# Reordered first FFN product: hi passes of two chunks ahead of the lo passes, with the matching y split and w1 load queues

A Trainium2 kernel in raw Bass, reviewed for correctness before it was run.

## The reference

~~~python
import numpy as np
import jax
import jax.numpy as jnp
def _softmax(x, axis=-1):
    return jax.nn.softmax(x, axis=axis)
def _gelu(x):
    return jax.nn.gelu(x, approximate=True)
def _silu(x):
    return jax.nn.silu(x)
def _sigmoid(x):
    return jax.nn.sigmoid(x)
def _layernorm(x, axis=-1, eps=1e-05):
    m = jnp.mean(x, axis=axis, keepdims=True)
    v = jnp.var(x, axis=axis, keepdims=True)
    return (x - m) / jnp.sqrt(v + eps)
def _scatter_add(tgt, idx, src, axis=0):
    return tgt.at[idx].add(src)
def _segment_sum(src, seg, n):
    return jax.ops.segment_sum(src, seg, n)
kernel_name = 'mk_adaln_ffn_d1_seqx_r4_63485c'
def setup_inputs(seed: int=0):
    np.random.seed(seed)
    _w = jnp.asarray
    def _rec_inputs():
        import jax
        import jax.numpy as jnp
        _rk = jax.random.key(seed)
        x = -7.109e-05 + 0.9999 * jax.random.normal(jax.random.fold_in(_rk, 1), (64, 64, 512), jnp.float32)
        _lenS = 64 - jax.random.randint(jax.random.fold_in(_rk, 7), (64,), 0, max(1, 64 // 4) + 1, jnp.int32)
        _lenS2 = 64 - jax.random.randint(jax.random.fold_in(_rk, 8), (64,), 0, max(1, 64 // 4) + 1, jnp.int32)
        itok_B_1_198 = jax.random.randint(jax.random.fold_in(_rk, 11), (64,), 1, 199, jnp.int32)
        return (x, itok_B_1_198)
    x, itok_B_1_198 = _rec_inputs()
    def _L0_cond_setup():
        import jax, jax.numpy as jnp
        import numpy as np
        B, C, T = (128, 64, 512)
        S, D = (200, 64)
        key = jax.random.key(seed)
        k1, k2, k3 = jax.random.split(key, 3)
        x = jax.random.normal(k1, (B, C, T), dtype=jnp.float32)
        conditions = jax.random.randint(k2, (B,), 0, S, dtype=jnp.int64)
        weights = jax.random.normal(k3, (S, C, D), dtype=jnp.float32) / jnp.sqrt(jnp.float32(C))
        return {'x': x, 'conditions': conditions, 'weights': weights}
    _L0_cond_all = _L0_cond_setup()
    _L0_cond_in = {k: v for k, v in _L0_cond_all.items() if k in ('weights',)}
    del _L0_cond_all
    def _L0_ffn_setup():
        import jax, jax.numpy as jnp
        import numpy as np
        TOP_K = 2
        key = jax.random.key(seed)
        ks = jax.random.split(key, 5)
        B, S, D, INTER, E = (4, 512, 512, 512, 8)
        x = jax.random.normal(ks[0], (B, S, D), dtype=jnp.float32)
        w1 = jax.random.normal(ks[1], (INTER, D), dtype=jnp.float32) * (1.0 / np.sqrt(D))
        w3 = jax.random.normal(ks[2], (INTER, INTER), dtype=jnp.float32) * (1.0 / np.sqrt(INTER))
        w2 = jax.random.normal(ks[3], (D, INTER), dtype=jnp.float32) * (1.0 / np.sqrt(INTER))
        wr = jax.random.normal(ks[4], (E, D), dtype=jnp.float32) * (1.0 / np.sqrt(D))
        return {'x': x, 'w1': w1, 'w3': w3, 'w2': w2, 'wr': wr}
    _L0_ffn_all = _L0_ffn_setup()
    _L0_ffn_in = {k: v for k, v in _L0_ffn_all.items() if k in ('w1', 'w3', 'w2', 'wr')}
    del _L0_ffn_all
    return {'x': x, 'itok_B_1_198': itok_B_1_198, 'L0_cond_weights': _L0_cond_in['weights'], 'L0_ffn_w1': _L0_ffn_in['w1'], 'L0_ffn_w3': _L0_ffn_in['w3'], 'L0_ffn_w2': _L0_ffn_in['w2'], 'L0_ffn_wr': _L0_ffn_in['wr']}
def reference(x, itok_B_1_198, L0_cond_weights, L0_ffn_w1, L0_ffn_w3, L0_ffn_w2, L0_ffn_wr):
    import jax
    import jax.numpy as jnp
    def _L0_cond_ref(x, conditions, weights):
        import jax, jax.numpy as jnp
        import numpy as np
        B, C, T = (128, 64, 512)
        S, D = (200, 64)
        w = weights[conditions]
        return jnp.einsum('bct,bcd->bdt', x, w)
    def _L0_ffn_ref(x, w1, w3, w2, wr):
        import jax, jax.numpy as jnp
        import numpy as np
        TOP_K = 2
        B, S, D = x.shape
        xr = x.reshape(-1, D)
        route_probs = jax.nn.softmax(xr @ wr.T, axis=-1)
        routes_k, indices_k = jax.lax.top_k(route_probs, TOP_K)
        gates = routes_k / jnp.sum(routes_k, axis=-1, keepdims=True)
        h = jax.nn.silu(xr @ w1.T)
        h = jax.nn.silu(h @ w3.T)
        h = h @ w2.T
        out = jnp.zeros_like(xr)
        for k in range(TOP_K):
            out = out.at[indices_k[:, k]].add(gates[:, k:k + 1] * h)
        return out.reshape(B, S, D)
    x = x + _L0_ffn_ref(_L0_cond_ref(x, itok_B_1_198, L0_cond_weights), L0_ffn_w1, L0_ffn_w3, L0_ffn_w2, L0_ffn_wr)
    return x
_drawn_inputs = setup_inputs
def setup_inputs(seed=0):
    import zlib
    import numpy as np
    out = dict(_drawn_inputs(seed))
    spreads = {}
    factors = {}
    for name, (base, spread) in spreads.items():
        noise = np.random.default_rng([zlib.crc32(name.encode()), seed]).standard_normal(out[name].shape)
        drawn = base * np.exp(spread * noise) if base else spread * noise
        out[name] = jnp.asarray(drawn.astype(out[name].dtype))
    for name, factor in factors.items():
        out[name] = (out[name] * factor).astype(out[name].dtype)
    return out
~~~

## The kernel before

This version passed the check below.

~~~python
from contextlib import ExitStack
import concourse.bass as bass
import numpy as np
from concourse import mybir
F32 = mybir.dt.float32
F32R = mybir.dt.float32r
I32 = mybir.dt.int32
ALU = mybir.AluOpType
ACT = mybir.ActivationFunctionType
AX_X = mybir.AxisListType.X
P = 128
QUAD = 32
FFN_BANKS = 3
def adaln_ffn(nc, x, cond, cond_w, w1T, w3T, w2T, wrT, ident, rank, out):
    B, C, T = x.shape
    NCOND, _, D = cond_w.shape
    E = rank.shape[1]
    KT = T // P
    BLK = 512
    NBLK = B * D // BLK
    NB = BLK // D
    NPAIR = NB // 2
    CH = BLK // P
    assert C == D == P // 2 and T == BLK and KT == CH == P // QUAD and B * D % BLK == 0
    x_blk = x.rearrange("b c t -> (b c) t").rearrange("(n j p) t -> n p j t", p=P, j=NPAIR)
    out_rows = out.rearrange("b c t -> (b c) t")
    out_blk = out_rows.rearrange("(n j p) t -> n p j t", p=P, j=NPAIR)
    with ExitStack() as ctx:
        def sb(name, shape, dt=F32):
            return ctx.enter_context(nc.sbuf_tensor(name, shape, dt))
        def sem(name):
            return ctx.enter_context(nc.semaphore(name))
        w1_raw, w3_raw, w2_raw = (sb(f"w{i}_raw", [P, KT, T]) for i in (1, 3, 2))
        w1_hi, w1_lo, w3_hi, w3_lo = (sb(n, [P, KT, T], F32R) for n in ("w1_hi", "w1_lo", "w3_hi", "w3_lo"))
        wr_sb = sb("wr_sb", [P, KT, QUAD])
        ident_sb = sb("ident_sb", [P, P])
        rank_sb = sb("rank_sb", [P, CH, E])
        cond_sb = sb("cond_sb", [1, B], I32)
        cond_neg = sb("cond_neg", [1, B], I32)
        cond_wrap = sb("cond_wrap", [1, B], I32)
        cond_idx = sb("cond_idx", [1, B], I32)
        x_sb = sb("x_sb", [P, NPAIR, T])
        wc_sb = sb("wc_sb", [P, NPAIR, P])
        y = sb("y", [P, KT, BLK])
        y_hi, y_lo = sb("y_hi", [P, KT, BLK], F32R), sb("y_lo", [P, KT, BLK], F32R)
        h1 = sb("h1", [P, KT, BLK])
        h1_hi, h1_lo = sb("h1_hi", [P, KT, BLK], F32R), sb("h1_lo", [P, KT, BLK], F32R)
        h2 = sb("h2", [P, CH, T])
        lpart = sb("lpart", [P, BLK])
        logits = sb("logits", [P, CH, E])
        top = sb("top", [P, CH])
        shifted = sb("shifted", [P, CH, E])
        expd = sb("expd", [P, CH, E])
        denom = sb("denom", [P, CH])
        rdenom = sb("rdenom", [P, CH])
        prob = sb("prob", [P, CH, E])
        best1, best2, pick1, pick2 = (sb(n, [P, CH]) for n in ("best1", "best2", "pick1", "pick2"))
        cand1, cand2, hot1, hot2 = (sb(n, [P, CH, E]) for n in ("cand1", "cand2", "hot1", "hot2"))
        rest = sb("rest", [P, CH, E])
        both = sb("both", [P, CH, E])
        kept = sb("kept", [P, CH, E])
        gsum, rgsum = sb("gsum", [P, CH]), sb("rgsum", [P, CH])
        gates = sb("gates", [P, CH, QUAD])
        s_sb = sb("s_sb", [P, T])
        sT_sb = sb("sT_sb", [P, KT, QUAD])
        x8 = sb("x8", [P, P])
        o8 = sb("o8", [P, P])
        def bank(name):
            return ctx.enter_context(nc.psum_tensor(name, [P, 512], F32))
        y_ps = [bank(f"y_ps{k}") for k in range(KT)]
        ffn_ps = [bank(f"ffn_ps{i}") for i in range(FFN_BANKS)]
        s_ps = bank("s_ps")
        lpart_ps = y_ps[0]
        turned_ps = y_ps[1]
        sT_ps = y_ps[2]
        o8_ps = y_ps[3]
        def quadrants(bank_):
            return bank_[:].rearrange("p (c q r) -> p c r q", c=CH, q=CH)[:, :, 0:E, :]
        def first_rows(q):
            return slice(q * QUAD, q * QUAD + E)
        cond_loaded, cond_step, cond_ready = sem("cond_loaded"), sem("cond_step"), sem("cond_ready")
        x_loaded, wc_loaded = sem("x_loaded"), sem("wc_loaded")
        wc_first = [sem(f"wc_first{j}") for j in range(NPAIR)]
        w1_loaded = [sem(f"w1_loaded{k}") for k in range(KT)]
        w3_loaded, w2_loaded = sem("w3_loaded"), sem("w2_loaded")
        consts_loaded, x8_zeroed, x8_loaded, stored = sem("consts_loaded"), sem("x8_zeroed"), sem("x8_loaded"), sem("stored")
        w1_hi_ready, w1_lo_ready = sem("w1_hi_ready"), sem("w1_lo_ready")
        w3_hi_ready, w3_lo_ready = sem("w3_hi_ready"), sem("w3_lo_ready")
        zeroed, wc_zeroed, s_zeroed = sem("zeroed"), sem("wc_zeroed"), sem("s_zeroed")
        y_done, y_copied = sem("y_done"), sem("y_copied")
        y_hi_ready, y_lo_ready = sem("y_hi_ready"), sem("y_lo_ready")
        ffn_done, ffn_read = sem("ffn_done"), sem("ffn_read")
        h1_hi_ready, h1_lo_ready = sem("h1_hi_ready"), sem("h1_lo_ready")
        lpart_done, lpart_copied, logits_done = sem("lpart_done"), sem("lpart_copied"), sem("logits_done")
        logits_ready = sem("logits_ready")
        shifted_ready, exp_ready, gates_ready = sem("shifted_ready"), sem("exp_ready"), sem("gates_ready")
        routing_step, top_ready = sem("routing_step"), sem("top_ready")
        s_done, s_copied, sT_done, sT_copied = sem("s_done"), sem("s_copied"), sem("sT_done"), sem("sT_copied")
        o8_done, o8_ready = sem("o8_done"), sem("o8_ready")
        NFFN = KT + CH
        ROUTING_STEPS = 18
        WARM_UP = 3
        back = [FFN_BANKS] * NFFN
        last_in = {i % FFN_BANKS: i for i in range(NFFN)}
        for i in range(FFN_BANKS):
            back[i] = i + NFFN - last_in[i]
        block = ctx.enter_context(nc.Block())
        def load_wc(eng, n, batches, loaded):
            for i in batches:
                j, h = i // 2, i % 2
                c = eng.value_load(cond_idx[0:1, bass.ds(n * NB + i, 1)], min_val=0, max_val=NCOND - 1)
                half = slice(h * C, (h + 1) * C)
                eng.dma_start(wc_sb[half, j, half], cond_w[bass.ds(c, 1)].rearrange("a c d -> (a c) d")
                              ).then_inc(loaded[j], 16)
        @block.sync
        def _(sp):
            sp.dma_start(cond_sb[:], cond.rearrange("(a b) -> a b", a=1)).then_inc(cond_loaded, 16)
            sp.dma_start(x_sb[:], x_blk[0]).then_inc(x_loaded, 16)
            sp.wait_ge(wc_zeroed, 1)
            sp.wait_ge(cond_ready, 1)
            load_wc(sp, 0, range(0, NB, 2), wc_first)
            sp.wait_ge(x_loaded, 16)
            for j in range(NPAIR):
                sp.wait_ge(wc_first[j], 2 * 16)
            sp.dma_start(out_rows[E:P, :], x_sb[E:P, 0, :]).then_inc(stored, 16)
            sp.dma_start(out_blk[0, :, 1:, :], x_sb[:, 1:, :]).then_inc(stored, 16)
            with sp.Fori(1, NBLK) as n:
                sp.wait_ge(y_done, n * KT)
                load_wc(sp, n, range(NB // 2), [wc_loaded] * NPAIR)
                sp.wait_ge(stored, n * 16 + 16)
                sp.dma_start(x_sb[:], x_blk[n]).then_inc(x_loaded, 16)
                load_wc(sp, n, range(NB // 2, NB), [wc_loaded] * NPAIR)
                sp.wait_ge(x_loaded, n * 16 + 16)
                sp.dma_start(out_blk[n], x_sb[:]).then_inc(stored, 16)
            sp.wait_ge(o8_ready, 1)
            for q in range(0, KT, 2):
                sp.dma_start(out_rows[0:E, q * P:(q + 1) * P], o8[first_rows(q), :]).then_inc(stored, 16)
            sp.wait_ge(stored, 16 * (NBLK + 1 + KT))
        @block.gpsimd
        def _(pool):
            pool.dma_start(wr_sb[:, :, 0:E], wrT.rearrange("(k p) e -> p k e", p=P)).then_inc(consts_loaded, 16)
            pool.dma_start(ident_sb[:], ident).then_inc(consts_loaded, 16)
            pool.dma_start(rank_sb[:], rank.rearrange("(a c) e -> a c e", a=1).to_broadcast([P, CH, E])
                           ).then_inc(consts_loaded, 16)
            for j in range(NPAIR):
                pool.wait_ge(wc_first[j], 2 * 16)
            pool.dma_start(w3_raw[:], w3T.rearrange("(k p) f -> p k f", p=P)).then_inc(w3_loaded, 16)
            pool.wait_ge(y_done, 2 * KT)
            pool.dma_start(w2_raw[:], w2T.rearrange("(k p) f -> p k f", p=P)).then_inc(w2_loaded, 16)
            pool.wait_ge(x8_zeroed, 1)
            for q in range(KT):
                pool.dma_start(x8[first_rows(q), :], x.rearrange("b c t -> (b c) t")[0:E, q * P:(q + 1) * P]
                               ).then_inc(x8_loaded, 16)
        @block.scalar
        def _(act):
            def load_w1(k):
                act.dma_start(w1_raw[:, k, :], w1T[k * P:(k + 1) * P, :]).then_inc(w1_loaded[k], 16)
            def copy_y(n):
                for k in range(KT):
                    act.wait_ge(y_done, n * KT + k + 1)
                    nc.scalar.copy(y[:, k, :], y_ps[k][:]).then_inc(y_copied, 1)
            def silu_h1(n):
                for m in range(KT):
                    i = n * NFFN + m
                    act.wait_ge(ffn_done, i + 1)
                    nc.scalar.activation(h1[:, m, :], ffn_ps[m % FFN_BANKS][:], ACT.Silu).then_inc(ffn_read, 1)
                    act.wait_ge(ffn_read, i + 1)
                    nc.scalar.copy(h1_hi[:, m, :], h1[:, m, :]).then_inc(h1_hi_ready, 1)
            def silu_h2(n):
                for c in range(CH):
                    i = n * NFFN + KT + c
                    act.wait_ge(ffn_done, i + 1)
                    nc.scalar.activation(h2[:, c, :], ffn_ps[(KT + c) % FFN_BANKS][:], ACT.Silu
                                         ).then_inc(ffn_read, 1)
            def exp_logits(n):
                act.wait_ge(shifted_ready, n + 1)
                nc.scalar.activation(expd[:], shifted[:], ACT.Exp).then_inc(exp_ready, 1)
            def step(n, last=False):
                if not (isinstance(n, int) and n == 0):
                    act.wait_ge(h1_lo_ready, n * KT)
                silu_h1(n)
                if not last:
                    act.wait_ge(lpart_done, n + 1)
                    act.wait_ge(y_lo_ready, n * KT + KT)
                    copy_y(n + 1)
                exp_logits(n)
                if not (isinstance(n, int) and n == 0):
                    act.wait_ge(s_done, n)
                silu_h2(n)
            load_w1(0)
            load_w1(1)
            act.wait_ge(wc_zeroed, 1)
            act.wait_ge(cond_ready, 1)
            for j in range(NPAIR):
                load_wc(act, 0, range(2 * j + 1, 2 * j + 2), wc_first)
                if j + 2 < KT:
                    load_w1(j + 2)
            copy_y(0)
            act.wait_ge(s_zeroed, 1)
            step(0)
            with act.Fori(1, NBLK - 1) as n:
                step(n)
            step(NBLK - 1, last=True)
            act.wait_ge(o8_ready, 1)
            for q in range(1, KT, 2):
                act.dma_start(out_rows[0:E, q * P:(q + 1) * P], o8[first_rows(q), :]).then_inc(stored, 16)
        @block.tensor
        def _(pe):
            def product_y(n):
                pe.wait_ge(x_loaded, n * 16 + 16)
                pe.wait_ge(wc_loaded, n * (16 * NB))
                for k in range(KT):
                    for j in range(NPAIR):
                        mm = nc.tensor.matmul(y_ps[k][:, j * P:(j + 1) * P], x_sb[:, j, k * P:(k + 1) * P],
                                              wc_sb[:, j, :], start=True, stop=True)
                    mm.then_inc(y_done, 1)
            def product_first_y():
                pe.wait_ge(x_loaded, 16)
                for j in range(NPAIR):
                    pe.wait_ge(wc_first[j], 2 * 16)
                    for k in range(KT):
                        mm = nc.tensor.matmul(y_ps[k][:, j * P:(j + 1) * P], x_sb[:, j, k * P:(k + 1) * P],
                                              wc_sb[:, j, :], start=True, stop=True)
                        if j == NPAIR - 1:
                            mm.then_inc(y_done, 1)
            def product_logits(n):
                pe.wait_ge(y_copied, n * KT + KT)
                for k in range(KT):
                    mm = nc.tensor.matmul(lpart_ps[k * QUAD:(k + 1) * QUAD, :], wr_sb[:, k, :], y[:, k, :],
                                          start=True, stop=True)
                mm.then_inc(lpart_done, 1)
            def turn_logits(n):
                pe.wait_ge(lpart_copied, n + 1)
                for c in range(CH):
                    mm = nc.tensor.transpose(turned_ps[:, c * P:(c + 1) * P], lpart[:, c * P:(c + 1) * P], ident_sb[:])
                mm.then_inc(logits_done, 1)
            def three_passes(bank_, lhs, rhs, first, last):
                (lhs_hi, lhs_lo), (rhs_hi, rhs_lo) = lhs, rhs
                nc.tensor.matmul(bank_[:], lhs_hi, rhs_hi, start=first, stop=False)
                nc.tensor.matmul(bank_[:], lhs_lo, rhs_hi, start=False, stop=False)
                return nc.tensor.matmul(bank_[:], lhs_hi, rhs_lo, start=False, stop=last)
            def bank_free(n, i):
                before = i - back[i]
                if isinstance(n, int) and n * NFFN + before < 0:
                    return
                pe.wait_ge(ffn_read, n * NFFN + before + 1)
            def product_h1(n, chunks, first=False):
                for m in chunks:
                    bank_free(n, m)
                    for k in range(KT):
                        if m == 0:
                            pe.wait_ge(y_hi_ready, n * KT + k + 1)
                            pe.wait_ge(y_lo_ready, n * KT + k + 1)
                            if first:
                                pe.wait_ge(w1_hi_ready, k + 1)
                                pe.wait_ge(w1_lo_ready, k + 1)
                        f = slice(m * P, (m + 1) * P)
                        mm = three_passes(ffn_ps[m % FFN_BANKS], (w1_hi[:, k, f], w1_lo[:, k, f]),
                                          (y_hi[:, k, :], y_lo[:, k, :]), k == 0, k == KT - 1)
                    mm.then_inc(ffn_done, 1)
            def product_h2(n, chunks):
                for c in chunks:
                    bank_free(n, KT + c)
                    for k in range(KT):
                        if c == 0:
                            pe.wait_ge(h1_hi_ready, n * KT + k + 1)
                            pe.wait_ge(h1_lo_ready, n * KT + k + 1)
                        t = slice(c * P, (c + 1) * P)
                        mm = three_passes(ffn_ps[(KT + c) % FFN_BANKS], (h1_hi[:, k, t], h1_lo[:, k, t]),
                                          (w3_hi[:, k, :], w3_lo[:, k, :]), k == 0, k == KT - 1)
                    mm.then_inc(ffn_done, 1)
            def sum_tokens(n, stop=False):
                pe.wait_ge(gates_ready, n + 1)
                pe.wait_ge(ffn_read, n * NFFN + NFFN)
                for c in range(CH):
                    mm = nc.tensor.matmul(s_ps[c * QUAD:(c + 1) * QUAD, :], gates[:, c, :], h2[:, c, :],
                                          start=False, stop=stop, skip_group_check=True)
                mm.then_inc(s_done, 1)
            def step(n, first=False, last=False):
                if first:
                    product_h1(n, range(1), first=True)
                    pe.wait_ge(consts_loaded, 16 * 3)
                    product_logits(n)
                    product_h1(n, range(1, 2))
                    turn_logits(n)
                    product_h1(n, range(2, KT))
                else:
                    product_h1(n, range(KT))
                    sum_tokens(n - 1)
                if not last:
                    pe.wait_ge(shifted_ready, n + 1)
                    product_y(n + 1)
                if first:
                    pe.wait_ge(w3_hi_ready, KT)
                    pe.wait_ge(w3_lo_ready, KT)
                product_h2(n, range(CH // 2))
                if not last:
                    product_logits(n + 1)
                product_h2(n, range(CH // 2, CH))
                if not last:
                    turn_logits(n + 1)
            pe.wait_ge(zeroed, 3)
            for _i in range(WARM_UP):
                mm = nc.tensor.matmul(s_ps[:], gates[:].rearrange("p c e -> p (c e)"), h2[:, 0, :],
                                      start=True, stop=False, skip_group_check=True)
            mm.then_inc(s_zeroed, 1)
            product_first_y()
            step(0, first=True)
            with pe.Fori(1, NBLK - 1) as n:
                step(n)
            step(NBLK - 1, last=True)
            sum_tokens(NBLK - 1, stop=True)
            pe.wait_ge(s_copied, 1)
            for k in range(KT):
                mm = nc.tensor.transpose(sT_ps[:, k * P:(k + 1) * P], s_sb[:, k * P:(k + 1) * P], ident_sb[:])
            mm.then_inc(sT_done, 1)
            pe.wait_ge(w2_loaded, 16)
            pe.wait_ge(sT_copied, 1)
            for k in range(KT):
                for q in range(KT):
                    mm = nc.tensor.matmul(o8_ps[q * QUAD:(q + 1) * QUAD, 0:P], sT_sb[:, k, :],
                                          w2_raw[:, k, q * P:(q + 1) * P], start=(k == 0), stop=(k == KT - 1))
            mm.then_inc(o8_done, 1)
        @block.vector
        def _(dve):
            def spread(small):
                return small[:].unsqueeze(2).to_broadcast([P, CH, E])
            def clamp_cond():
                dve.wait_ge(cond_loaded, 16)
                nc.vector.tensor_scalar(cond_neg[:], cond_sb[:], 0, NCOND, ALU.is_lt, ALU.mult).then_inc(cond_step, 1)
                dve.wait_ge(cond_step, 1)
                nc.vector.tensor_tensor(cond_wrap[:], cond_sb[:], cond_neg[:], ALU.add).then_inc(cond_step, 1)
                dve.wait_ge(cond_step, 2)
                nc.vector.tensor_scalar(cond_idx[:], cond_wrap[:], 0, NCOND - 1, ALU.max, ALU.min
                                        ).then_inc(cond_ready, 1)
            def split_w1():
                for k in range(KT):
                    dve.wait_ge(w1_loaded[k], 16)
                    nc.vector.tensor_copy(w1_hi[:, k, :], w1_raw[:, k, :]).then_inc(w1_hi_ready, 1)
                    dve.wait_ge(w1_hi_ready, k + 1)
                    nc.vector.tensor_tensor(w1_lo[:, k, :], w1_raw[:, k, :], w1_hi[:, k, :].bitcast(F32), ALU.subtract
                                            ).then_inc(w1_lo_ready, 1)
            def split_w3():
                dve.wait_ge(w3_loaded, 16)
                for k in range(KT):
                    nc.vector.tensor_copy(w3_hi[:, k, :], w3_raw[:, k, :]).then_inc(w3_hi_ready, 1)
                    dve.wait_ge(w3_hi_ready, k + 1)
                    nc.vector.tensor_tensor(w3_lo[:, k, :], w3_raw[:, k, :], w3_hi[:, k, :].bitcast(F32), ALU.subtract
                                            ).then_inc(w3_lo_ready, 1)
            def split_y(n):
                for k in range(KT):
                    dve.wait_ge(y_copied, n * KT + k + 1)
                    nc.vector.tensor_copy(y_hi[:, k, :], y[:, k, :]).then_inc(y_hi_ready, 1)
                    dve.wait_ge(y_hi_ready, n * KT + k + 1)
                    nc.vector.tensor_tensor(y_lo[:, k, :], y[:, k, :], y_hi[:, k, :].bitcast(F32), ALU.subtract
                                            ).then_inc(y_lo_ready, 1)
            def split_h1(n):
                for m in range(KT):
                    dve.wait_ge(h1_hi_ready, n * KT + m + 1)
                    nc.vector.tensor_tensor(h1_lo[:, m, :], h1[:, m, :], h1_hi[:, m, :].bitcast(F32), ALU.subtract
                                            ).then_inc(h1_lo_ready, 1)
            def shift_logits(n):
                dve.wait_ge(lpart_done, n + 1)
                nc.vector.tensor_copy(lpart[:], lpart_ps[:]).then_inc(lpart_copied, 1)
                dve.wait_ge(logits_done, n + 1)
                nc.vector.tensor_reduce(logits[:], quadrants(turned_ps), AX_X, ALU.add).then_inc(logits_ready, 1)
                dve.wait_ge(logits_ready, n + 1)
                nc.vector.tensor_reduce(top[:], logits[:], AX_X, ALU.max).then_inc(top_ready, 1)
                dve.wait_ge(top_ready, n + 1)
                nc.vector.tensor_tensor(shifted[:], logits[:], spread(top), ALU.subtract).then_inc(shifted_ready, 1)
            def make_gates(n):
                done = n * ROUTING_STEPS
                dve.wait_ge(exp_ready, n + 1)
                nc.vector.tensor_reduce(denom[:], expd[:], AX_X, ALU.add).then_inc(routing_step, 1)
                dve.wait_ge(routing_step, done + 1)
                nc.vector.reciprocal(rdenom[:], denom[:]).then_inc(routing_step, 1)
                dve.wait_ge(routing_step, done + 2)
                nc.vector.tensor_tensor(prob[:], expd[:], spread(rdenom), ALU.mult).then_inc(routing_step, 1)
                dve.wait_ge(routing_step, done + 3)
                nc.vector.tensor_reduce(best1[:], prob[:], AX_X, ALU.max).then_inc(routing_step, 1)
                dve.wait_ge(routing_step, done + 4)
                nc.vector.tensor_tensor(cand1[:], prob[:], spread(best1), ALU.is_ge).then_inc(routing_step, 1)
                dve.wait_ge(routing_step, done + 5)
                nc.vector.tensor_tensor(cand1[:], cand1[:], rank_sb[:], ALU.mult).then_inc(routing_step, 1)
                dve.wait_ge(routing_step, done + 6)
                nc.vector.tensor_reduce(pick1[:], cand1[:], AX_X, ALU.max).then_inc(routing_step, 1)
                dve.wait_ge(routing_step, done + 7)
                nc.vector.tensor_tensor(hot1[:], rank_sb[:], spread(pick1), ALU.is_equal).then_inc(routing_step, 1)
                dve.wait_ge(routing_step, done + 8)
                nc.vector.scalar_tensor_tensor(out=rest[:], in0=hot1[:], scalar=-2.0, in1=prob[:],
                                               op0=ALU.mult, op1=ALU.add).then_inc(routing_step, 1)
                dve.wait_ge(routing_step, done + 9)
                nc.vector.tensor_reduce(best2[:], rest[:], AX_X, ALU.max).then_inc(routing_step, 1)
                dve.wait_ge(routing_step, done + 10)
                nc.vector.tensor_tensor(cand2[:], rest[:], spread(best2), ALU.is_ge).then_inc(routing_step, 1)
                dve.wait_ge(routing_step, done + 11)
                nc.vector.tensor_tensor(cand2[:], cand2[:], rank_sb[:], ALU.mult).then_inc(routing_step, 1)
                nc.vector.tensor_tensor(gsum[:], best1[:], best2[:], ALU.add).then_inc(routing_step, 1)
                dve.wait_ge(routing_step, done + 13)
                nc.vector.tensor_reduce(pick2[:], cand2[:], AX_X, ALU.max).then_inc(routing_step, 1)
                nc.vector.reciprocal(rgsum[:], gsum[:]).then_inc(routing_step, 1)
                dve.wait_ge(routing_step, done + 15)
                nc.vector.tensor_tensor(hot2[:], rank_sb[:], spread(pick2), ALU.is_equal).then_inc(routing_step, 1)
                dve.wait_ge(routing_step, done + 16)
                nc.vector.tensor_tensor(both[:], hot1[:], hot2[:], ALU.add).then_inc(routing_step, 1)
                dve.wait_ge(routing_step, done + 17)
                nc.vector.tensor_tensor(kept[:], prob[:], both[:], ALU.mult).then_inc(routing_step, 1)
                dve.wait_ge(routing_step, done + 18)
                dve.wait_ge(s_done, n)
                nc.vector.tensor_tensor(gates[:, :, 0:E], kept[:], spread(rgsum), ALU.mult).then_inc(gates_ready, 1)
            def step(n, last=False):
                split_h1(n)
                if not last:
                    split_y(n + 1)
                make_gates(n)
                if not last:
                    shift_logits(n + 1)
            nc.vector.memset(wc_sb[:], 0.0).then_inc(wc_zeroed, 1)
            nc.vector.memset(gates[:], 0.0).then_inc(zeroed, 1)
            nc.vector.memset(h2[:, 0, :], 0.0).then_inc(zeroed, 1)
            nc.vector.memset(wr_sb[:, :, E:], 0.0).then_inc(zeroed, 1)
            clamp_cond()
            nc.vector.memset(sT_sb[:, :, E:], 0.0)
            nc.vector.memset(x8[:], 0.0).then_inc(x8_zeroed, 1)
            split_w1()
            split_y(0)
            dve.wait_ge(consts_loaded, 16 * 3)
            shift_logits(0)
            split_w3()
            dve.wait_ge(s_zeroed, 1)
            step(0)
            with dve.Fori(1, NBLK - 1) as n:
                step(n)
            step(NBLK - 1, last=True)
            dve.wait_ge(s_done, NBLK)
            nc.vector.tensor_copy(s_sb[:], s_ps[:]).then_inc(s_copied, 1)
            dve.wait_ge(sT_done, 1)
            nc.vector.tensor_reduce(sT_sb[:, :, 0:E], quadrants(sT_ps), AX_X, ALU.add).then_inc(sT_copied, 1)
            dve.wait_ge(x8_loaded, 16 * KT)
            dve.wait_ge(o8_done, 1)
            nc.vector.tensor_tensor(o8[:], o8_ps[:, 0:P], x8[:], ALU.add).then_inc(o8_ready, 1)
def kernel(x, itok_B_1_198, L0_cond_weights, L0_ffn_w1, L0_ffn_w3, L0_ffn_w2, L0_ffn_wr):
    import concourse.bacc as bacc
    from concourse.bass_utils import run_bass_kernel_spmd
    experts = L0_ffn_wr.shape[0]
    ident = np.eye(P, dtype=np.float32)
    rank = np.tile(np.arange(experts, 0, -1, dtype=np.float32), (4, 1))
    arrays = {
        "x": np.ascontiguousarray(x),
        "cond": np.ascontiguousarray(itok_B_1_198),
        "cond_w": np.ascontiguousarray(L0_cond_weights),
        "w1T": np.ascontiguousarray(np.asarray(L0_ffn_w1).T),
        "w3T": np.ascontiguousarray(np.asarray(L0_ffn_w3).T),
        "w2T": np.ascontiguousarray(np.asarray(L0_ffn_w2).T),
        "wrT": np.ascontiguousarray(np.asarray(L0_ffn_wr).T),
        "ident": ident,
        "rank": rank,
    }
    nc = bacc.Bacc("TRN2", target_bir_lowering=False, num_devices=1)
    aps = {n: nc.dram_tensor(n, a.shape, mybir.dt.from_np(a.dtype), kind="ExternalInput").ap()
           for n, a in arrays.items()}
    out = nc.dram_tensor("out", x.shape, F32, kind="ExternalOutput").ap()
    adaln_ffn(nc, out=out, **aps)
    result = run_bass_kernel_spmd(nc, [arrays], core_ids=[0])
    return result.results[0]["out"]
~~~

## The change

The change lets TensorE start the first FFN product as soon as the high parts of y exist. For the first two output chunks, all products with `y_hi` run first into two PSUM banks, and the products with `y_lo` close both sums afterwards. VectorE therefore writes all four `y_hi` slices before any `y_lo` slice. At start-up, two of the four w1 slices move to the GpSimd DMA queue so that the Activation queue reaches the conditional weights sooner.

~~~diff
--- before.py
+++ after.py
@@ -138,8 +138,10 @@
             sp.wait_ge(stored, 16 * (NBLK + 1 + KT))
         @block.gpsimd
         def _(pool):
             pool.dma_start(wr_sb[:, :, 0:E], wrT.rearrange("(k p) e -> p k e", p=P)).then_inc(consts_loaded, 16)
+            for k in range(2, KT):
+                pool.dma_start(w1_raw[:, k, :], w1T[k * P:(k + 1) * P, :]).then_inc(w1_loaded[k], 16)
             pool.dma_start(ident_sb[:], ident).then_inc(consts_loaded, 16)
             pool.dma_start(rank_sb[:], rank.rearrange("(a c) e -> a c e", a=1).to_broadcast([P, CH, E])
                            ).then_inc(consts_loaded, 16)
             for j in range(NPAIR):
@@ -152,10 +154,8 @@
                 pool.dma_start(x8[first_rows(q), :], x.rearrange("b c t -> (b c) t")[0:E, q * P:(q + 1) * P]
                                ).then_inc(x8_loaded, 16)
         @block.scalar
         def _(act):
-            def load_w1(k):
-                act.dma_start(w1_raw[:, k, :], w1T[k * P:(k + 1) * P, :]).then_inc(w1_loaded[k], 16)
             def copy_y(n):
                 for k in range(KT):
                     act.wait_ge(y_done, n * KT + k + 1)
                     nc.scalar.copy(y[:, k, :], y_ps[k][:]).then_inc(y_copied, 1)
@@ -186,16 +186,13 @@
                 exp_logits(n)
                 if not (isinstance(n, int) and n == 0):
                     act.wait_ge(s_done, n)
                 silu_h2(n)
-            load_w1(0)
-            load_w1(1)
+            for k in range(2):
+                act.dma_start(w1_raw[:, k, :], w1T[k * P:(k + 1) * P, :]).then_inc(w1_loaded[k], 16)
             act.wait_ge(wc_zeroed, 1)
             act.wait_ge(cond_ready, 1)
-            for j in range(NPAIR):
-                load_wc(act, 0, range(2 * j + 1, 2 * j + 2), wc_first)
-                if j + 2 < KT:
-                    load_w1(j + 2)
+            load_wc(act, 0, range(1, NB, 2), wc_first)
             copy_y(0)
             act.wait_ge(s_zeroed, 1)
             step(0)
             with act.Fori(1, NBLK - 1) as n:
@@ -243,19 +240,33 @@
                 before = i - back[i]
                 if isinstance(n, int) and n * NFFN + before < 0:
                     return
                 pe.wait_ge(ffn_read, n * NFFN + before + 1)
-            def product_h1(n, chunks, first=False):
-                for m in chunks:
+            def product_h1_head(n, first=False):
+                for m in range(2):
                     bank_free(n, m)
+                    f = slice(m * P, (m + 1) * P)
                     for k in range(KT):
                         if m == 0:
                             pe.wait_ge(y_hi_ready, n * KT + k + 1)
-                            pe.wait_ge(y_lo_ready, n * KT + k + 1)
                             if first:
                                 pe.wait_ge(w1_hi_ready, k + 1)
                                 pe.wait_ge(w1_lo_ready, k + 1)
-                        f = slice(m * P, (m + 1) * P)
+                        nc.tensor.matmul(ffn_ps[m][:], w1_hi[:, k, f], y_hi[:, k, :], start=(k == 0), stop=False)
+                        nc.tensor.matmul(ffn_ps[m][:], w1_lo[:, k, f], y_hi[:, k, :], start=False, stop=False)
+                for m in range(2):
+                    f = slice(m * P, (m + 1) * P)
+                    for k in range(KT):
+                        if m == 0:
+                            pe.wait_ge(y_lo_ready, n * KT + k + 1)
+                        mm = nc.tensor.matmul(ffn_ps[m][:], w1_hi[:, k, f], y_lo[:, k, :],
+                                              start=False, stop=(k == KT - 1))
+                    mm.then_inc(ffn_done, 1)
+            def product_h1(n, chunks):
+                for m in chunks:
+                    bank_free(n, m)
+                    f = slice(m * P, (m + 1) * P)
+                    for k in range(KT):
                         mm = three_passes(ffn_ps[m % FFN_BANKS], (w1_hi[:, k, f], w1_lo[:, k, f]),
                                           (y_hi[:, k, :], y_lo[:, k, :]), k == 0, k == KT - 1)
                     mm.then_inc(ffn_done, 1)
             def product_h2(n, chunks):
@@ -277,16 +288,17 @@
                                           start=False, stop=stop, skip_group_check=True)
                 mm.then_inc(s_done, 1)
             def step(n, first=False, last=False):
                 if first:
-                    product_h1(n, range(1), first=True)
+                    product_h1_head(n, first=True)
                     pe.wait_ge(consts_loaded, 16 * 3)
                     product_logits(n)
-                    product_h1(n, range(1, 2))
+                    product_h1(n, range(2, 3))
                     turn_logits(n)
+                    product_h1(n, range(3, KT))
+                else:
+                    product_h1_head(n)
                     product_h1(n, range(2, KT))
-                else:
-                    product_h1(n, range(KT))
                     sum_tokens(n - 1)
                 if not last:
                     pe.wait_ge(shifted_ready, n + 1)
                     product_y(n + 1)
@@ -350,8 +362,9 @@
             def split_y(n):
                 for k in range(KT):
                     dve.wait_ge(y_copied, n * KT + k + 1)
                     nc.vector.tensor_copy(y_hi[:, k, :], y[:, k, :]).then_inc(y_hi_ready, 1)
+                for k in range(KT):
                     dve.wait_ge(y_hi_ready, n * KT + k + 1)
                     nc.vector.tensor_tensor(y_lo[:, k, :], y[:, k, :], y_hi[:, k, :].bitcast(F32), ALU.subtract
                                             ).then_inc(y_lo_ready, 1)
             def split_h1(n):
~~~

## The check

The check is the build for the chip, then a run in the instruction-level simulator with its race detector on. The run must end, and the outputs must be finite and agree with the reference within bounds. The ways it can end:

A. it passes
B. a data race: two accesses to the same memory (SBUF, PSUM or DRAM) that nothing orders, a PSUM bank conflict among them
C. a semaphore race: a wait that different increments can meet, or an increment or clear that is not ordered with a wait and can change what the wait sees
D. deadlock or hang: instructions wait on each other for ever, whether the build finds the cycle, the simulator stops, or the run times out
E. NaN or inf turns up in an output or on the way
F. wrong values: finite, but they differ from the reference by more than the check allows
G. a read of memory that was never written or still holds another tile's data, or an access out of bounds
H. the build refuses the kernel: no space, an operand or instruction that the hardware rules do not allow, or a check of the builder such as low-precision accumulation
I. the chip stops the program with an error

## The review, before the run

**PSUM accumulation in `product_h1_head` (highest risk).** Two groups are now open together, in `ffn_ps[0]` and `ffn_ps[1]`.
- These are separate banks. The Trainium skill's PSUM page says a starting matmul clears written-bits only in its own 2 KiB bank and the quadrants it writes. `start=(k == 0)` on bank 1 therefore cannot drop bank 0's partial sum.
- Each bank gets one start (k=0, hi·hi), seven further hi passes, then four `y_lo` passes with `stop=(k == KT - 1)`. That is 12 matmuls, the same set that `three_passes` gave.
- Interleaved groups without `skip_group_check` already exist in the `o8_ps` loop, so the group check accepts the pattern.

**Bank reuse.** `last_in` is {0:6, 1:7, 2:5}, so `back[0:3]` is 2, 2, 5 and the rest are 3.
- Trip n waits `ffn_read` ≥ 8n−1 before bank 0 and ≥ 8n before bank 1. Those are items 6 and 7 of the previous trip, the last users of the banks.
- Chunk 2 waits for 8n−2 and chunk 3 for 8n+1. Chunk 3 reuses bank 0 after ScalarE has read item 0.
- At n=0 the negative cases return early, and chunk 3 waits for 1.

**`ffn_done` order.** The head increments once after chunk 0's last lo pass and once after chunk 1's, then come chunks 2 and 3. `silu_h1` waits for 8n+1 to 8n+4 in that order. ScalarE reads bank 0 while TensorE finishes bank 1, so there is no bank conflict.

**y_hi and y_lo, write to read.**
- The m=0 hi loop waits `y_hi_ready` and, on the first trip, both w1 semaphores for every k. The m=1 hi loop inherits these waits.
- The m=0 lo loop waits `y_lo_ready` for every k before use.
- On VectorE, `y_lo[k]` still waits `y_hi_ready` ≥ n·4+k+1 before reading `y_hi[k]`.
- Four `y_hi_ready` increments now run with no wait on that semaphore between them. They come from one in-order engine, and `h1_lo_ready` already works that way.

**y_hi and y_lo, reuse.** `split_y(n + 1)` follows `split_h1(n)`. Its last wait, `h1_hi_ready` ≥ 4n+4, follows `ffn_done` for chunk 3, so every TensorE read of trip n is over.

**y reuse.** `copy_y(n + 1)` waits `y_lo_ready` ≥ 4n+4 and `lpart_done`. The last subtract waited for all four hi copies, so both VectorE reads and the logits read are covered.

**Deadlock.**
- First trip: `product_logits(0)` now follows both head chunks. The head needs w1, `y_hi` and `y_lo`, and VectorE produces all of them before it waits for `consts_loaded` and `lpart_done`.
- `turn_logits(0)` needs only the `lpart` copy, which VectorE makes straight after `lpart_done`.
- Chunk 3 needs `ffn_read` ≥ 1. ScalarE supplies it after chunk 0 and after `s_zeroed`.
- Loop: `bank_free(n, 1)` needs `silu_h2(n - 1)` to finish. That waits for `ffn_done` and `s_done` values TensorE issued in the previous step, so no cycle closes.

**Loads.**
- Each `w1_loaded[k]` has one DMA, on ScalarE for k=0,1 and GpSimd for k=2,3. The slices are disjoint.
- The two GpSimd loads have no wait ahead of them. `consts_loaded` still receives three increments of 16.
- `range(1, NB, 2)` gives j=0..3 with h=1, which pairs with SP's even batches. Each `wc_first[j]` still reaches 32.

**Other checks.** No caller still passes `first` to `product_h1`, and no use of `load_w1` remains. Shapes and dtypes are unchanged. Only the fp32 summation order of h1 changes. Routing uses separate logits from unsplit y, so expert choice is untouched.

**Least trusted place:** the two open accumulation groups in `product_h1_head`, together with `bank_free(n, 1)` now waiting before chunk 0 closes. Both work out by the counts above.

Chances: A 93%, B 2%, C 1%, D 1%, E 0.5%, F 1%, G 0.5%, H 1%, I 0%.

Forecast: A.

## The result

The version passed the check.

## Which parts matter

Each of these was run through the same check:

- the change without its part at lines 142 to 142 (from `pool.dma_start(ident_sb[:], ident).then_inc(consts_loaded, 16)`) of the kernel before: deadlocked ("DeadlockException: Deadlock detected! / simulate(): machine quiescent with 25 timeline(s) still parked — deadlock: /   core 0 I-1119: parked on SemWait { wait: SyncWait { sync_type: semaphore, id: 111, ant_name: Some("w1_loaded2"), wait_mode: sem_ge_imm, wait_value: Some(16), wait_reg: None }, receive_overhead_ns: 7 }")
- the change without its part at lines 156 to 157 (from `def load_w1(k):`) of the kernel before: passed the check

## Why

The whole change passed the build, the simulator with its race detector, and the comparison with the reference. The two part-runs bear on the w1 loads only. The other places below rest on that pass and on the code.

**w1 loads.** Each slice has one DMA on its own semaphore. ScalarE loads k=0 and k=1 with `for k in range(2):`, and GpSimd loads the rest with `for k in range(2, KT):`. Together they cover KT=4.
- Without the GpSimd part the run deadlocked, parked on `w1_loaded2` with wait value 16. The only wait on that semaphore is `dve.wait_ge(w1_loaded[k], 16)` in `split_w1`.
- In VectorE's order, `split_w1()` stands before `split_y(0)`. In TensorE's order, the head's first wait on the first trip is for `y_hi_ready`, which only `split_y` increments.
- So VectorE waits for an increment that no engine issues, and TensorE waits behind VectorE. This is a missing producer, not a cycle.
- The change without the removal of `load_w1` passed. That removal is clean-up, since nothing calls the helper any more.

**Two open sums.** `ffn_ps[0]` and `ffn_ps[1]` are separate PSUM tensors, each [P, 512] in fp32 and so a full 2 KiB bank. A starting matmul clears written-bits only in its own bank. Each bank receives one start, seven more passes with `y_hi`, and four with `y_lo`: the same twelve products as before. Placing both sums in one bank would let the second start drop the first sum (not run).

**Bank reuse.** With NFFN=8 and three banks, `back` is 2, 2, 5, 3, ….
- For n ≥ 1, the head waits for `ffn_read` ≥ 8n−1 (bank 0) and ≥ 8n (bank 1). Both waits now come before chunk 0 closes.
- The increment that reaches 8n is ScalarE's last read in `silu_h2(n - 1)`. It needs `ffn_done` = 8n, which TensorE issues at the end of `product_h2` in the step before. The holder therefore precedes the waiter in TensorE's order.
- Chunk 3 waits for 8n+1, after the head has closed chunk 0.
- A head of four chunks, with banks taken modulo three, would place that wait before `ffn_done` could reach 8n+1. ScalarE could not read bank 0 and TensorE would stop (not run).

**y_hi and y_lo.** The hi loop for m=0 waits `y_hi_ready` for each k, and the lo loop for m=0 waits `y_lo_ready` for each k. On the same engine the hi passes for m=1 follow the first of these loops, and the lo passes for m=1 follow the second. Dropping the moved `y_lo_ready` wait would leave the first trip's lo reads unordered (not run). On VectorE each subtract keeps `dve.wait_ge(y_hi_ready, n * KT + k + 1)`.

**Reuse over trips.** `split_y(n + 1)` comes after `split_h1(n)`, whose last wait is `h1_hi_ready` ≥ 4n+4. That value follows `ffn_done` = 8n+4, when TensorE has finished reading both halves of y for trip n. `copy_y(n + 1)` waits `y_lo_ready` ≥ 4n+4, and the last subtract behind it had waited for all four hi copies. The logits read is covered by the wait on `lpart_done`.

**First trip.** `product_logits(0)` now follows both head chunks. VectorE's `split_w1()` and `split_y(0)` precede its own waits on `consts_loaded` and `lpart_done`, so the head never waits on something behind those.

**Not settled.** No run isolates the matmul reordering, the `split_y` reordering or the moved waits. The result shows no timing and no error margin.

## On a chip

A simulator pass leaves open how far the w1 loads on the GpSimd queue are delayed on a chip: the Trainium skill's SBUF page says VectorE operations in a two-port mode lock GpSimd out of writing descriptors, which would cost time and not order, because each of these w1 loads has its own semaphore. How the hi/lo float32r products round on a chip, and so the margin against the bound, rests on nothing shown.

## The review in hindsight

The forecast of A was right. The deciding step was the bank arithmetic, "Trip n waits `ffn_read` ≥ 8n−1 before bank 0 and ≥ 8n before bank 1", joined to the deadlock argument that `silu_h2(n - 1)` waits for `ffn_done` and `s_done` values that TensorE issued in the previous step. That closed the one wait that had moved ahead of an unfinished sum.

The load count "Each `w1_loaded[k]` has one DMA" also held, and the part-run confirms that it matters: without the GpSimd loads, the run parked on `w1_loaded2`.

One step was looser than it reads. The `o8_ps` loop was taken as precedent for the group check, but its open groups lie in different quadrants of one bank, while the head's lie in two banks. The conclusion held, though it rested on a similar pattern and not the same one.

## What to carry to other kernels

When loads move from one queue to another, list each semaphore's increments over all engines again; one range left uncovered parks its waiter for ever, as the run without the GpSimd loads shows. When passes are regrouped so that several PSUM sums, each begun by a starting matmul, are open at once, give each sum its own bank or its own quadrants of a bank, since the PSUM page says a starting matmul clears written-bits over its whole bank in the quadrants it writes. Then check that no bank wait moved ahead of an open sum's last pass depends on that sum being closed.
